# A change to a kernel

A Trainium2 kernel in raw Bass. Each change is traced through the code before it is run; then its result is given, and at the end why.

## The inputs

The reference program's inputs, by name, type and shape:

~~~text
x: float32 [3125, 128]
src: int32 [103125]
dst: int32 [103125]
edge_attr_32: float32 [103125, 32]
L0_gnn_Wq: float32 [256, 128]
L0_gnn_bq: float32 [256]
L0_gnn_Wk: float32 [256, 128]
L0_gnn_bk: float32 [256]
L0_gnn_Wv: float32 [256, 128]
L0_gnn_bv: float32 [256]
L0_gnn_We: float32 [256, 32]
L0_gnn_Wskip: float32 [128, 128]
L0_gnn_bskip: float32 [128]
L0_gnn_ln1_g: float32 [128]
L0_gnn_ln1_b: float32 [128]
L0_gnn_W1: float32 [256, 128]
L0_gnn_b1: float32 [256]
L0_gnn_W2: float32 [128, 256]
L0_gnn_b2: float32 [128]
L0_gnn_ln2_g: float32 [128]
L0_gnn_ln2_b: float32 [128]
L1_gnn_W0: float32 [128, 256]
L1_gnn_as0: float32 [4, 64]
L1_gnn_ad0: float32 [4, 64]
L1_gnn_b0: float32 [256]
L1_gnn_W1: float32 [256, 256]
L1_gnn_as1: float32 [4, 64]
L1_gnn_ad1: float32 [4, 64]
L1_gnn_b1: float32 [256]
L1_gnn_W2: float32 [256, 128]
L1_gnn_as2: float32 [4, 32]
L1_gnn_ad2: float32 [4, 32]
L1_gnn_b2: float32 [128]
L2_gnn_base_w_src: float32 [128, 128]
L2_gnn_spline_w_src: float32 [128, 128, 11]
L2_gnn_base_w_dst: float32 [128, 128]
L2_gnn_spline_w_dst: float32 [128, 128, 11]
L2_gnn_double_attn: float32 [1, 4, 32]
L2_gnn_bias: float32 [128]
L2_gnn_prelu_a: float32 []
L3_gnn_Wq: float32 [4, 128, 32]
L3_gnn_Wk: float32 [4, 128, 32]
L3_gnn_Wv: float32 [4, 128, 32]
~~~

## The kernel

This version passes the check below. Parts that the changes do not touch are left out, as marked.

~~~python
from contextlib import ExitStack
import numpy as np
import concourse.bass as bass
from concourse import mybir
F32 = mybir.dt.float32
I32 = mybir.dt.int32
BF16 = mybir.dt.bfloat16
ALU = mybir.AluOpType
ACT = mybir.ActivationFunctionType
X = mybir.AxisListType.X
P = 128
N = 3125
# ... lines 13 to 17 left out
G = 5
NG = NB // G
# ... lines 20 to 22 left out
GE = 2 * P
CT = 24
GC = CT // 2
NGR = (E + NB * (GE - 1)) // GE
SIZES = [GC] * 34 + [7, 6, 6]
NCH = len(SIZES)
BASE = [sum(SIZES[:k]) for k in range(NCH + 1)]
# ... lines 30 to 34 left out
QK = 4
QN = QK * P
RING = 3
OWN_AT = NCH % RING * CT
SLOTS = RING * GC
HALO = GE + 2
EPAIRS = E + 1 + GE + 2
ROW = CT + 2
# ... lines 43 to 50 left out
    def sb(self, name, shape, dt=F32, stack=None):
        return (stack or self.keep).enter_context(self.nc.sbuf_tensor(name, shape, dt))
    def dram(self, name, shape, dt=F32):
        return self.nc.dram_tensor(name, shape, dt, kind="Internal").ap()
class Phase:
# ... lines 56 to 65 left out
    def sb(self, name, shape, dt=F32):
        return self.stack.enter_context(self.nc.sbuf_tensor(f"{self.name}_{name}", shape, dt))
    def ps(self, name, shape, dt=F32):
        return self.stack.enter_context(self.nc.psum_tensor(f"{self.name}_{name}", shape, dt))
# ... lines 70 to 81 left out
class Chain:
    def __init__(self, eng, sem, steps=None):
        self.eng, self.sem, self.steps, self.k, self.base, self.first = eng, sem, steps, 0, 0, steps is None
        self.fixed = steps is not None
    def begin(self, i):
        if self.fixed:
            assert self.k in (0, self.steps), self.k
            self.base = i * self.steps
        elif isinstance(i, int):
            self.base, self.first = 0, True
        else:
            if self.first:
                self.steps = self.k
            self.base, self.first = i * self.steps, False
        self.k = 0
    def link(self, ins):
        self.k += 1
        ins.then_inc(self.sem, 1)
        self.eng.wait_ge(self.sem, self.base + self.k)
# ... lines 101 to 105 left out
def reuse(eng, sem, i, per_step=1):
    if not (isinstance(i, int) and i == 0):
        eng.wait_ge(sem, i * per_step)
# ... lines 109 to 111 left out
def bcast(ap, shape, axis):
    return ap.unsqueeze(axis).to_broadcast(shape)
def prepare(c, T, x_in, heads_in, dst_rows, pairs, W, table, spare):
    nc = c.nc
    ph = Phase(c, "prep")
# ... lines 117 to 126 left out
    before = ph.sb("before", [NB, 1])
# ... lines 128 to 150 left out
    gp = ph.sb("gp", [P, QK, HALO, 2], I32)
    dstf = ph.sb("dstf", [P, QK, HALO])
    spare = spare.rearrange("p b f -> p (b f)")
# ... lines 154 to 161 left out
    pt = ph.ps("pt", [P, 8, 512])
    node_in = NodeIn(c, T, ph, pt, W, table, spare[:, 2 * QK * GE + QK * (GE + 1):])
# ... lines 164 to 167 left out
    with nc.Block() as block:
        @block.gpsimd
        def _(g):
# ... lines 171 to 174 left out
            g.memset(T.ident[:], 0.0).then_inc(s("blank"), 1)
# ... lines 176 to 191 left out
        def _(sp):
            sp.dma_start(heads_i[:], heads_in.partition_broadcast(NB)).then_inc(s("heads_in"), 16)
            sp.wait_ge(s("x_pad"), 1)
            sp.dma_start(T.xs[:, 0:NB - 1, :],
                         x_in[0:(NB - 1) * P, :].rearrange("(b p) f -> p b f", p=P)).then_inc(s("x_in"), 16)
            sp.dma_start(T.xs[0:N - (NB - 1) * P, NB - 1, :], x_in[(NB - 1) * P:N, :]).then_inc(s("x_in"), 16)
# ... lines 198 to 208 left out
            for h in range(4):
                sp.dma_start(T.pen[h * ROW:h * ROW + CT, 0:FULL, :],
                             d_pen[0:FULL * CT, :].rearrange("(c t) e -> t c e", t=CT)).then_inc(s("pen_in"), 16)
                for k in SHORT:
                    sp.dma_start(T.pen[h * ROW:h * ROW + 2 * SIZES[k], k, :],
                                 d_pen[2 * BASE[k]:2 * BASE[k + 1], :]).then_inc(s("pen_in"), 16)
            sp.wait_ge(s("meta_out"), 16)
            sp.dma_start(meta_row[:], d_meta.rearrange("q o -> (q o)").unsqueeze(0)).then_inc(s("meta_in"), 16)
            sp.wait_ge(s("pen_in"), 64 * (1 + len(SHORT)))
            sp.wait_ge(s("meta_in"), 16)
            sp.wait_ge(s("rel_out"), 16)
# ... lines 220 to 230 stand in the diff
                    bank = 5 + (2 * n + u) % 3
                    if 2 * n + u >= 2:
                        pe.wait_ge(s("cols"), 2 * n + u - 2)
# ... lines 234 to 247 stand in the diff
            ch.begin(0)
            v.memset(T.xs[:, NB - 1, :], 0.0).then_inc(s("x_pad"), 1)
            v.memset(T.ones[:], 1.0)
            v.memset(T.one[:], 1.0)
# ... lines 252 to 259 left out
            v.tensor_copy(by_head(T.turn)[:, :, 1:ROW], by_head(T.ident)[:, :, 0:ROW - 1])
            v.tensor_copy(by_head(T.turn)[:, :, 0], by_head(T.ident)[:, :, ROW - 1])
            v.tensor_copy(qid[:], i_grp[:])
            v.wait_ge(s("heads_in"), 16)
            ch.link(v.tensor_copy(heads[:], heads_i[:]))
# ... lines 265 to 270 stand in the diff
            ch.link(v.scalar_tensor_tensor(begin[:], tile_f[:], float(P), inside[:], ALU.mult, ALU.add))
            v.tensor_copy(beginB[:], begin[:].to_broadcast([NB, P])).then_inc(s("beginB"), 1)
            v.memset(S[:, NB:NB + 1], float(E))
            v.wait_ge(s("begin_ps"), 1)
            ch.link(v.tensor_copy(S[:, 0:NB], pt[:, 7, 0:NB]))
            ch.link(v.tensor_tensor(cnt[:], S[:, 1:NB + 1], S[:, 0:NB], ALU.subtract))
            ch.link(v.tensor_scalar(cnt[:], cnt[:], float(GE - 1), None, ALU.add))
# ... lines 278 to 283 left out
            ch.link(v.scalar_tensor_tensor(D[:], qst[:], -float(GE), S[:, 0:NB], ALU.mult, ALU.add))
            v.tensor_copy(dD[:, 0:1], D[:, 0:1])
            ch.link(v.tensor_tensor(dD[:, 1:NB], D[:, 1:NB], D[:, 0:NB - 1], ALU.subtract))
            v.tensor_reduce(blk1[:], ge[:], X, ALU.add)
            ch.link(v.tensor_tensor(geD[:], ge[:], bcast(dD[:], [P, QK, NB], 1), ALU.mult))
            ch.link(v.tensor_reduce(e0r[:], geD[:], X, ALU.add))
            ch.link(v.scalar_tensor_tensor(e0[:], qid[:], float(GE), e0r[:], ALU.mult, ALU.add))
            ch.link(v.tensor_scalar(e0[:], e0[:], float(E), None, ALU.min))
            v.tensor_copy(e0i[:], e0[:]).then_inc(s("e0i"), 1)
            v.tensor_scalar(blk128[:], blk1[:], -1.0, float(P), ALU.add, ALU.mult)
# ... lines 294 to 303 stand in the diff
                            ).then_inc(s("relf"), 1)
            v.wait_ge(s("relf"), 1)
            v.tensor_scalar(rel_b[:], relf[:], 255.0, None, ALU.min).then_inc(s("rel_b"), 1)
            v.tensor_copy(srcf[:], gp[:, :, 1:GE + 1, 0]).then_inc(s("srcf"), 1)
            ch.link(v.tensor_tensor(newf[:], dstf[:, :, 1:GE + 2], dstf[:, :, 0:GE + 1], ALU.not_equal))
            v.tensor_scalar(penf[:], newf[:], LOW, None, ALU.mult).then_inc(s("penf"), 1)
            v.tensor_scalar(later, newf[:, :, 0:GE], 0.0, NEG, ALU.is_equal, ALU.mult).then_inc(s("later"), 1)
            v.wait_ge(s("penf"), 1)
            for u in range(2):
# ... lines 313 to 328 stand in the diff
            for k in SHORT:
                v.tensor_copy(firsts[:, 1, k:k + 1], meta_row[:, BASE[k]:BASE[k] + 1, 0])
            v.tensor_copy(firsts[:, 1, 0:FULL], meta_row[:, 0:BASE[FULL], 0].rearrange("p (c g) -> p c g", g=GC)[:, :, 0]
                          ).then_inc(s("firsts"), 1)
            for d in range(2):
                at = 1 - d
                whole = meta_row[:, 0:BASE[FULL], 2 + 2 * d:4 + 2 * d].rearrange("p (c g) o -> p c g o", g=GC)
                v.tensor_copy(T.pent[:, 0:FULL, d, at:CT + at].rearrange("p c (g u) -> p c g u", u=2), whole)
                for k in SHORT:
                    n = 2 * SIZES[k]
                    v.tensor_copy(T.pent[:, k, d, at:n + at].rearrange("p (g u) -> p g u", u=2),
                                  meta_row[:, BASE[k]:BASE[k + 1], 2 + 2 * d:4 + 2 * d])
                    v.memset(T.pent[:, k, d, n + at:CT + at], 0.0)
# ... lines 342 to 354 stand in the diff
    ph = Phase(c, name)
    s = ph.sem
    gat, conv, dot, gatv2 = [kind == k for k in ("gat", "conv", "dot", "gatv2")]
    HT = H * ROW
    kept = ring
    ring = ph.sb("ring", [P, RING, CT, W]) if kept is None else kept.rearrange("p (r t) w -> p r t w", r=RING)
    if conv:
        rel_row = ph.sb("rel_row", [P, RB, RG, 2 * P], BF16)
        ohT = ph.sb("ohT", [P, OHB, 2, P], BF16)
        offT = ph.sb("offT", [P, OHB, 2 * P], BF16)
    else:
# ... lines 366 to 372 stand in the diff
    ex_ps = ph.ps("ex_ps", [P, 4 if conv else EXB, 512])
    sc_ps = ph.ps("sc_ps", [P, SCB, 512])
    mx_ps = ph.ps("mx_ps", [P, 512])
    if gatv2:
# ... lines 377 to 382 left out
    else:
        low = ph.sb("low", [P, HT])
# ... lines 385 to 389 left out
        passes = ph.sb("passes", [1, 2, HT])
        pen = ph.sb("pen", [HT, P + 1])
        V_T, ROWS, INTO, WHOLE, DELTA = 0, P, 352, 360, 480
        row_of = lambda d: mx_ps[0:1, ROWS + d * HT:ROWS + (d + 1) * HT]
    by_head = lambda ap: ap.rearrange("p (h t) -> p h t", h=H)
    tiles_of = lambda ap: by_head(ap)[:, :, 0:CT]
    if gat:
        ex_sum = ph.sb("ex_sum", [P, CT, 8])
        sums = ph.sb("sums", [P, HT])
        leaky = ph.sb("leaky", [P, HT])
# ... lines 400 to 406 stand in the diff
        raw = spare[:, 4 * P:4 * P + HT]
    if conv:
        spare = T.xs[:].rearrange("p b f -> p (b f)")
        junk = spare[:, 0:4 * W].rearrange("p (u h w) -> p u h w", u=2, h=H)
        msgs = spare[:, 4 * W:4 * W + 4 * F].rearrange("p (b u f) -> p b u f", b=2, u=2)
        oh = spare[:, 4 * W + 4 * F:4 * W + 4 * F + OHB * GE].rearrange("p (b u e) -> p b u e", b=OHB, u=2)
        p_sb = spare[:, NB * P - RING * HT:].rearrange("p (r t) -> p r t", r=RING)
# ... lines 414 to 418 left out
    with nc.Block() as block:
        @block.gpsimd
        def _(gp):
            for ch in range(NCH):
                r = ch % RING
                gp.wait_ge(s("ix"), ch + 1)
                for g in range(SIZES[ch]):
                    if ch >= RING:
                        gp.wait_ge(s("scat"), BASE[ch - RING] + g + 1)
# ... lines 428 to 435 left out
        def _(sp):
            def landed(ch):
                for g in range(SIZES[ch]):
                    sp.wait_ge(s(f"got{ch % RING * GC + g}"), 32 * (ch // RING) + 32)
# ... lines 440 to 445 left out
            def attributes(ch, r, g):
                n = BASE[ch] + g
                first = sp.value_load(T.e0[0:1, bass.ds(n, 1)], min_val=0, max_val=E)
                if ch >= RING:
                    sp.wait_ge(s("scat"), BASE[ch - RING] + g + 1)
# ... lines 451 to 472 left out
            def own_rows(i, to):
                sp.dma_start(to[:, i * G:(i + 1) * G, :], rows_of(table, i)).then_inc(s("own_in"), 16)
# ... lines 475 to 503 left out
            if kept is not None:
                for i in range(NG):
                    sp.wait_ge(s("scat"), BASE[NCH - RING + ((i + 1) * G - 1) // CT + 1])
# ... lines 507 to 524 left out
        def _(v):
# ... lines 526 to 586 left out
            def messages(i, r, g):
                if conv:
                    return
                if g == 0:
                    v.wait_ge(s("p"), (2 if gat else 1) * (i + 1))
                rows = ring[:, r, 2 * g:2 * g + 2, :]
                if gatv2:
                    rows = rows.rearrange("p u (h c) -> p u h c", h=H)
                    val = rows[:, :, :, 0:C]
                    v.tensor_tensor(val, val, rows[:, :, :, C:].to_broadcast([P, 2, H, C]), ALU.mult
# ... lines 597 to 603 stand in the diff
                block_of = v.value_load(T.blk[0:1, bass.ds(m, 1)], min_val=0, max_val=NB - 1)
                v.wait_ge(s("scat"), m + 1)
                v.nop(nofuse=True)
                v.wait_ge(s("added"), m + SCB)
                here = acc[:, bass.ds(block_of, 1), :].rearrange("p o f -> p (o f)")
                v.tensor_tensor(here, here, sc_ps[:, m % SCB, 0:F], ALU.add).then_inc(s("added"), 1)
            def shrink_sums(ch):
                v.wait_ge(s("shrink"), ch + 1)
                block_of = v.value_load(T.blk[0:1, bass.ds(BASE[ch], 1)], min_val=0, max_val=NB - 1)
                v.nop(nofuse=True)
                v.wait_ge(s("added"), BASE[ch] + SCB)
# ... lines 615 to 617 left out
                else:
                    here = acc[:, bass.ds(block_of, 1), :].rearrange("p o (h c) -> p (o h) c", h=H)
                    v.tensor_tensor(here, here, bcast(shrink[:], [P, H, F // H], 2), ALU.mult).then_inc(s("shrunk"), 1)
                v.wait_ge(s("shrunk"), ch + 1)
            def node_maxima(ch, r, at):
# ... lines 623 to 625 left out
                if at == -1:
                    mc.begin(ch)
                    if ct < CT:
                        for of in [leaky[:], own[:]] if gat else []:
                            v.memset(by_head(of)[:, :, ct:CT], LOW)
                        v.memset(by_head(lg[:, r if conv else 0, :])[:, :, ct:CT], LOW).then_inc(s("short"), 1)
                        v.wait_ge(s("short"), ch - FULL + 1)
                    if gat:
                        v.wait_ge(s("chunk_in"), ch + 1)
                        v.wait_ge(s("ex"), BASE[ch + 1])
# ... lines 636 to 651 left out
                    if dot:
                        v.wait_ge(s("logits"), BASE[ch + 1])
# ... lines 654 to 678 left out
                if at == 7:
# ... lines 680 to 682 left out
                    if gat:
                        v.tensor_tensor(low_own[:], own[:], maxima, ALU.subtract).then_inc(s("low"), 1)
                    v.tensor_tensor(low[:], base, maxima, ALU.subtract).then_inc(s("low"), 1)
                    v.tensor_tensor(delta[:], by_head(runs[:, 0, 0:HT])[:, :, 0], by_head(maxima[0:1])[:, :, 0],
                                    ALU.subtract).then_inc(s("delta"), 1)
# ... lines 688 to 694 left out
            def all_maximum(ch, at):
                if at == -1:
# ... lines 697 to 700 left out
                    v.wait_ge(s("logits"), BASE[ch + 1])
# ... lines 702 to 714 left out
                if at == 3:
                    v.wait_ge(s("delta_all"), ch + 1)
                    v.nop(nofuse=True)
                    v.tensor_copy(T.level[:, ch, :], mx_ps[:, P:P + 2]).then_inc(s("low"), 1)
# ... lines 719 to 750 left out
            v.memset(acc, 0.0).then_inc(s("added"), SCB)
# ... lines 752 to 761 left out
            v.wait_ge(s("added"), NGR + SCB)
        @block.tensor
        def _(pe):
            def expand(i, r, g, use):
# ... lines 766 to 779 left out
                if gat:
                    for u in range(2):
                        t = 2 * g + u
                        at = t % 12 * 24
# ... lines 784 to 801 left out
            def scatter(i, r, g):
# ... lines 803 to 810 left out
                pe.wait_ge(s("msg"), m + 1)
# ... lines 812 to 817 left out
            def node_maxima(ch, r, at):
                if at == 0:
                    if conv:
                        pe.wait_ge(s("logits"), 2 * BASE[ch + 1])
# ... lines 822 to 827 left out
                    pe.transpose(mx_ps[0:HT, V_T:V_T + P], lg[:, r if conv else 0, :], T.ident[:]).then_inc(s("v_T"), 1)
                if at == 2:
# ... lines 830 to 832 left out
                    pe.transpose(row_of(1), bwd[:, 0:1], T.ident[0:HT, 0:HT]).then_inc(s("rows_T"), 1)
# ... lines 834 to 839 left out
                if at == 6:
                    pe.wait_ge(s("whole"), ch + 1)
                    pe.nop(nofuse=True)
                    pe.transpose(mx_ps[:, WHOLE:WHOLE + HT], whole[:], T.ident[0:HT, 0:HT]).then_inc(s("whole_T"), 1)
# ... lines 844 to 848 left out
            def all_maximum(ch, at):
                if at == 0:
                    pe.wait_ge(s("by_v"), ch + 1)
                    pe.nop(nofuse=True)
                    pe.transpose(mx_ps[0:1, 0:P], top1[:], T.ident[:]).then_inc(s("v_T"), 1)
# ... lines 854 to 878 left out
        def _(a):
            def turned_one_hot(i, g):
# ... lines 881 to 885 left out
                a.activation(offT[:, n % OHB, :], rel_row[:, n // RG % RB, n % RG, :], ACT.Abs, bias=T.pid[:],
                             scale=-1.0).then_inc(s("offT"), 1)
# ... lines 888 to 892 left out
                a.activation(ohT[:, n % OHB].rearrange("p u e -> p (u e)"), offT[:, n % OHB, :], ACT.Relu, bias=T.one[:],
                             scale=-1.0).then_inc(s("ohT"), 1)
            def messages(i, r, g):
# ... lines 896 to 900 left out
                for u in range(2):
                    t = 2 * g + u
                    for h in range(H):
                        last = a.activation(msgs[:, m % 2, u, h * W:(h + 1) * W], ring[:, r, t, :], ACT.Copy,
                                            scale=p_sb[:, r, h * ROW + t:h * ROW + t + 1])
                last.then_inc(s("msg"), 1)
            def widened(n):
# ... lines 908 to 911 left out
                a.copy(ohT[:, n % 2], turned[:, n // RG % RB, n % RG]).then_inc(s("ohT"), 1)
            def indices(ch, r):
                a.copy(ixb[:, r, 0:2 * SIZES[ch]], T.src[:, bass.ds(2 * BASE[ch], 2 * SIZES[ch])]).then_inc(s("ix"), 1)
            def tile_passes(ch):
                a.copy(pen[:], T.pen[0:HT, bass.ds(ch, 1), :].rearrange("p o e -> p (o e)")).then_inc(s("passes"), 1)
# ... lines 917 to 919 left out
            def weights(ch, r):
                ct = 2 * SIZES[ch]
                if gat:
                    a.wait_ge(s("low"), 2 * ch + 1)
                    a.nop(nofuse=True)
                    q_at = ring[:, r, 0:ct, :].rearrange("p t (h c) -> p h t c", h=H)[:, :, :, C + 1]
                    a.activation(q_at, tiles_in(low_own[:], ct), ACT.Exp).then_inc(s("p"), 1)
                    a.wait_ge(s("low"), 2 * ch + 2)
                else:
                    a.wait_ge(s("low"), ch + 1)
                a.nop(nofuse=True)
                if gatv2:
                    a.activation(ring[:, r, 0:ct, :].rearrange("p t (h c) -> p t h c", h=H)[:, :, :, C],
                                 lg[:, 0, 0:H * ct].rearrange("p (t h) -> p t h", h=H), ACT.Exp,
# ... lines 934 to 940 stand in the diff
                    tile_passes(ch + 1)
            def shrinks(ch):
                a.wait_ge(s("shrink_log"), ch + 1)
                a.nop(nofuse=True)
                a.activation(shrink[:], shrink_log[:], ACT.Exp).then_inc(s("shrink"), 1)
# ... lines 946 to 966 left out
class Dense:
    def __init__(self, c, T, name, acc=None, ph=None, pt=None):
        self.c, self.T, self.nc = c, T, c.nc
        self.ph = ph or Phase(c, name)
        self.s, self.sb = self.ph.sem, self.ph.sb
        self.pt = self.ph.ps("pt", [P, 8, 512]) if pt is None else pt
# ... lines 973 to 977 left out
    def group(self, ap, i):
        return ap[:, bass.ds(i * G, G)]
    def hT_slot(self, j):
        return self.pt[:, 5 + j // 4, (j % 4) * P:(j % 4) * P + P]
    def norm_vector(self, v, ch, i, src, out, tag, relu=False, gain=None, shift=None):
        s, small, cen, stats, mv = self.s, self.small, self.cen, self.stats, self.mv
        for j in range(G):
            last = v.bn_stats(out=stats[:, j, :], in_=src[:, j, :])
        ch.link(last)
        v.nop(nofuse=True)
        for j in range(G):
            last = v.bn_aggr(out=mv[:, j, :], in_=stats[:, j, :])
        ch.link(last)
        v.tensor_scalar(small[:, 1, :], mv[:, :, 1], LN_EPS, None, ALU.add).then_inc(s(f"{tag}_var"), 1)
        if gain is None:
            v.tensor_tensor(cen[:], src, bcast(mv[:, :, 0], [P, G, P], 2), ALU.subtract)
        else:
            for j in range(G):
                v.scalar_tensor_tensor(cen[:, j, :], src[:, j, :], mv[:, j, 0:1], gain[:], ALU.subtract, ALU.mult)
        v.wait_ge(s(f"{tag}_std"), i + 1)
        ch.link(v.reciprocal(small[:, 2, :], small[:, 2, :]))
        for j in range(G):
            rstd = small[:, 2, j:j + 1]
            if gain is None:
                last = v.tensor_scalar(out[:, j, :], cen[:, j, :], rstd, 0.0, ALU.mult, ALU.max)
            else:
                last = v.scalar_tensor_tensor(out[:, j, :], cen[:, j, :], rstd, shift[:], ALU.mult, ALU.add)
        return last
    def norm_scalar(self, a, i, tag):
        a.wait_ge(self.s(f"{tag}_var"), i + 1)
        a.activation(self.small[:, 2, :], self.small[:, 1, :], ACT.Sqrt).then_inc(self.s(f"{tag}_std"), 1)
def rows_of(table, i, n=G):
    return table[bass.ds(i * (G * P), n * P), :].rearrange("(b p) w -> p b w", p=P)
class NodeIn:
    def __init__(self, c, T, ph, pt, W, table, spare):
# ... lines 1013 to 1074 stand in the diff
        v.tensor_tensor(prod[:, side], w[:, :, 0:HC], bcast(vec[:], [P, parts, HC], 1), ALU.mult
                        ).then_inc(s("w_prod"), 1)
    v.wait_ge(s("w_prod"), 2)
    for side in range(2):
        v.tensor_reduce(w[:, :, HC + side * heads:HC + (side + 1) * heads],
                        prod[:, side].rearrange("p m (h c) -> p m h c", h=heads), X, ALU.add).then_inc(s("w_full"), 1)
def in_three(eng, sem, parts, x, rest, base=0):
    eng.tensor_copy(parts(0), x).then_inc(sem, 1)
    eng.wait_ge(sem, base + 1)
    eng.tensor_tensor(rest, x, parts(0), ALU.subtract).then_inc(sem, 1)
    eng.wait_ge(sem, base + 2)
    eng.tensor_copy(parts(1), rest).then_inc(sem, 1)
    eng.wait_ge(sem, base + 3)
    eng.tensor_tensor(rest, rest, parts(1), ALU.subtract).then_inc(sem, 1)
    eng.wait_ge(sem, base + 4)
    eng.tensor_copy(parts(2), rest).then_inc(sem, 1)
# ... lines 1091 to 1099 left out
def node_after_conv(c, T, W, acc, table):
    H, C, HC = 2, 160, 256
    ph = Phase(c, "conv_out")
    s, sb = ph.sem, ph.sb
    pt = ph.ps("pt", [P, 8, 512])
# ... lines 1105 to 1129 left out
    with c.nc.Block() as block:
        @block.gpsimd
        def _(gp):
            gp.memset(T.xs[:, NB - 1, :], 0.0).then_inc(s("x_pad"), 1)
            gp.wait_ge(s("weights_in"), 16 * n_loads)
            gp.wait_ge(s("x_in"), 32)
            for i in range(NG):
# ... lines 1137 to 1139 left out
                gp.wait_ge(s("h1"), i + 1)
                gp.tensor_tensor(h1b[:], h1[:], bcast(vecs["b2"][:], [P, G, P], 1), ALU.add).then_inc(s("h1b"), 1)
        @block.sync
        def _(sp):
            for k, (n, _) in names.items():
                sp.dma_start(w[k][:], W[n]).then_inc(s("weights_in"), 16)
            for k, t in vecs.items():
                sp.dma_start(t[:], W[vec_of[k]].partition_broadcast(P)).then_inc(s("weights_in"), 16)
            sp.dma_start(w0[:, 0, 0:HC], W["L1_W0"]).then_inc(s("weights_in"), 16)
            sp.dma_start(T.xs[:, 0:NB - 1, :], W["x"][0:(NB - 1) * P, :].rearrange("(b p) f -> p b f", p=P)
                         ).then_inc(s("x_in"), 16)
            sp.wait_ge(s("x_pad"), 1)
            sp.dma_start(T.xs[0:N - (NB - 1) * P, NB - 1, :], W["x"][(NB - 1) * P:N, :]).then_inc(s("x_in"), 16)
            for i in range(NG):
                sp.wait_ge(s("rows"), i + 1)
                sp.dma_start(rows_of(table, i), rows[:].rearrange("p g h c -> p g (h c)")).then_inc(s("rows_out"), 16)
            sp.wait_ge(s("rows_out"), 16 * NG)
        @block.vector
        def _(v):
            ch = Chain(v, s("dve"))
            ch.begin(0)
            def attention(i):
# ... lines 1162 to 1166 left out
                v.tensor_tensor(att[:, :, 0:66].rearrange("p g (h c) -> p g h c", h=H), mine[:, :, :, P:],
                                bcast(rden[:], [P, G, H, 33], 3), ALU.mult).then_inc(s("agg"), 1)
# ... lines 1169 to 1217 left out
            v.wait_ge(s("weights_in"), 16 * n_loads)
            v.tensor_tensor(passing[:], w["wskip"][:], T.ident[:], ALU.add).then_inc(s("passing"), 1)
# ... lines 1220 to 1231 left out
        def _(pe):
# ... lines 1233 to 1270 left out
            def turn_h(i):
# ... lines 1272 to 1274 left out
                pe.transpose(pt[:, 6, P:2 * P], h[:, 4, :], T.ident[:]).then_inc(s("hT_ps"), 1)
# ... lines 1276 to 1280 left out
            pe.wait_ge(s("weights_in"), 16 * n_loads)
# ... lines 1282 to 1300 left out
        def _(a):
# ... lines 1302 to 1304 left out
            def take_sums(i):
# ... lines 1306 to 1308 left out
                a.copy(attT[:], pt[0:67, 0:G, 2 * P:3 * P]).then_inc(s("aggT"), 1)
            def next_h(i):
                a.wait_ge(s("shift3"), i + 1)
                for j in range(G):
                    last = a.activation(h[:, j, :], T.xs[:, i * G + j, :], ACT.Relu, bias=shift3[:, j:j + 1],
                                        scale=std[:, 2, j:j + 1])
# ... lines 1315 to 1322 left out
            def take_rows(i):
                a.wait_ge(s("xp_ps"), i + 1)
                reuse(a, s("rows_out"), i, 16)
                a.copy(ab[:, blocks(i), :], pt[:, 3:8, HC:HC + 8]).then_inc(s("ab"), 1)
                a.copy(rows[:, :, :, 65], pt[:, 3:8, HC:HC + 4])
                a.copy(rows[:, :, :, 0:64], pt[:, 3:8, 0:HC].rearrange("p g (h c) -> p g h c", h=4)).then_inc(s("rows"), 1)
            a.wait_ge(s("one"), 1)
            for k in range(NG + 1):
                if k < NG:
                    take_sums(k)
                if k:
# ... lines 1334 to 1336 left out
                    a.wait_ge(s("hT_ps"), k)
                    a.copy(hT[:, 0:4, :], pt[:, 7, :].rearrange("p (g n) -> p g n", g=4))
                    a.copy(hT[:, 4, :], pt[:, 6, P:2 * P]).then_inc(s("hT"), 1)
                if k < NG:
# ... lines 1341 to 1343 left out
                    a.copy(h1T[:, 4, :], pt[:, 1, 0:P]).then_inc(s("h1T"), 1)
# ... lines 1345 to 1357 left out
def node_between_gats(c, T, W, name, bias_n, w_n, as_n, ad_n, HC, acc, ring, table):
    H, C = 4, 64
    CO = HC // H
    ph = Phase(c, name)
    s, sb = ph.sem, ph.sb
    pt = ph.ps("pt", [P, 8, 512])
# ... lines 1364 to 1379 left out
    with c.nc.Block() as block:
        @block.sync
        def _(sp):
            sp.dma_start(w[:, :, 0:HC], W[w_n]).then_inc(s("weights_in"), 16)
            for k, t in vecs.items():
                sp.dma_start(t[:], W[vec_of[k]].partition_broadcast(P)).then_inc(s("weights_in"), 16)
# ... lines 1386 to 1401 left out
        def _(v):
            ch = Chain(v, s("dve"))
            ch.begin(0)
            def divided(i):
# ... lines 1406 to 1411 left out
                v.tensor_tensor(o[:, i % 2].rearrange("p g (h c) -> p g h c", h=H), here[:, :, :, 0:C],
                                bcast(rden[:], [P, G, H, C], 3), ALU.mult).then_inc(s("o"), 1)
# ... lines 1414 to 1483 left out
def node_kan(c, T, W, acc, own, table, att):
    H, C = 4, 32
    HC = H * (C + 1)
    ph = Phase(c, "kan")
    s, sb = ph.sem, ph.sb
    pt = ph.ps("pt", [P, 8, 512])
# ... lines 1490 to 1510 left out
    with c.nc.Block() as block:
# ... lines 1512 to 1521 left out
        def _(gp):
# ... lines 1523 to 1531 left out
            for n in range(NG * G):
# ... lines 1533 to 1535 left out
                gp.wait_ge(s("square1"), n + 1)
                gp.tensor_tensor(cube1[:, n % 2], cube1[:, n % 2], near1[:, n % 2], ALU.mult).then_inc(s("cube1"), 1)
        @block.vector
        def _(v):
# ... lines 1540 to 1576 left out
            def splines(n):
# ... lines 1578 to 1580 left out
                v.tensor_tensor(feat[:, n % 3], cube2[:, n % 3], cube1[:, n % 2], ALU.subtract).then_inc(s("splines"), 1)
# ... lines 1582 to 1585 left out
            v.wait_ge(s("weights_in"), 48)
# ... lines 1587 to 1605 left out
        def _(pe):
            def turn(i):
# ... lines 1608 to 1611 left out
                last.then_inc(s("hT_ps"), 1)
# ... lines 1613 to 1630 left out
        def _(a):
            ch = Chain(a, s("act"))
            ch.begin(0)
            def next_h(i):
                a.wait_ge(s("shift"), i + 1)
                for j in range(G):
                    last = a.activation(T.hs[:, i * G + j, :], T.xs[:, i * G + j, :], ACT.Relu, bias=shift[:, j:j + 1],
                                        scale=std[:, j:j + 1])
# ... lines 1639 to 1642 left out
            def features(i):
                a.wait_ge(s("hT_ps"), i + 1)
                reuse(a, s("silu"), i)
                a.copy(hT[:, 0:512], pt[:, 5, :])
                a.copy(hT[:, 512:], pt[:, 6, 0:P]).then_inc(s("hT"), 1)
                a.wait_ge(s("hT"), i + 1)
                a.activation(ex[:], hT[:], ACT.Exp, scale=-1.0).then_inc(s("ex"), 1)
# ... lines 1650 to 1652 left out
            def squares(n):
# ... lines 1654 to 1657 left out
                a.activation(cube2[:, n % 3], near2[:, n % 3], ACT.Square, scale=6.0 ** -0.5).then_inc(s("square2"), 1)
                a.wait_ge(s("near1"), n + 1)
                a.activation(cube1[:, n % 2], near1[:, n % 2], ACT.Square, scale=(4.0 / 6.0) ** 0.5).then_inc(s("square1"), 1)
            def results(i):
# ... lines 1662 to 1664 left out
                a.copy(rows[:], pt[:, 0:G, 0:HC]).then_inc(s("both"), 1)
# ... lines 1666 to 1681 left out
def node_after_kan(c, T, W, acc, table):
    H, C = 4, 32
    d = Dense(c, T, "kan_out", acc)
    s, pt = d.s, d.pt
# ... lines 1686 to 1705 left out
    with c.nc.Block() as block:
        @block.sync
        def _(sp):
            sp.dma_start(w[:], W["L3_w"]).then_inc(s("weights_in"), 16)
            sp.dma_start(bias[:], W["L2_bias"].partition_broadcast(P)).then_inc(s("weights_in"), 16)
            sp.dma_start(slope[:], W["L2_prelu_a"].partition_broadcast(P)).then_inc(s("weights_in"), 16)
            for i in range(NG):
                sp.wait_ge(s("qvk"), i + 1)
                sp.dma_start(rows_of(table, i), rows[:, i % 2]).then_inc(s(f"qvk_out{i % 2}"), 16)
# ... lines 1715 to 1717 left out
        def _(v):
# ... lines 1719 to 1733 left out
            v.wait_ge(s("weights_in"), 48)
            for i in range(NG):
# ... lines 1736 to 1746 left out
                d.norm_vector(v, ch, i, x3[:], h[:], "ln").then_inc(s("h"), 1)
        @block.tensor
        def _(pe):
            pe.wait_ge(s("weights_in"), 48)
            for i in range(NG):
# ... lines 1752 to 1755 left out
                last.then_inc(s("hT_ps"), 1)
# ... lines 1757 to 1761 left out
        def _(a):
            a.wait_ge(s("one"), 2)
            a.wait_ge(s("rise"), 1)
            a.activation(part[:], rise[:], ACT.Exp).then_inc(s("part"), 1)
            d.norm_scalar(a, 0, "ln")
            for i in range(NG):
                a.wait_ge(s("hT_ps"), i + 1)
                a.copy(hT[:], pt[:, 0:G, 3 * P:4 * P]).then_inc(s("hT"), 1)
# ... lines 1770 to 1775 left out
                a.copy(rows[:, i % 2, :, 0:P], pt[:, 0:G, 0:P]).then_inc(s("qvk"), 1)
    d.ph.close()
def node_out(c, T, acc, out):
    H, C = 4, 32
    ph = Phase(c, "out")
# ... lines 1781 to 1786 left out
    with c.nc.Block() as block:
        @block.vector
        def _(v):
# ... lines 1790 to 1795 left out
            v.tensor_tensor(res[:], T.xs[:], o[:], ALU.add).then_inc(s("res"), 1)
# ... lines 1797 to 1806 left out
def build(nc, A, out):
    c = Ctx(nc)
    T = Tables()
    T.ident = c.sb("ident", [P, P])
    T.ones = c.sb("ones", [1, P])
    T.iota = c.sb("iota", [P, P])
    T.turn = c.sb("turn", [4 * ROW, 4 * ROW])
    T.pid = c.sb("pid", [P, 1])
    T.one = c.sb("one", [P, 1])
    T.xs = c.sb("xs", [P, NB, P])
    T.hs = c.sb("hs", [P, NB, P])
    T.src = c.sb("src", [P, 2 * QN], I32)
    T.rel = c.sb("rel", [P, 2 * QN])
    T.flag = c.sb("flag", [P, 2 * QN])
    T.blk = c.sb("blk", [1, QN], I32)
    T.e0 = c.sb("e0", [1, QN], I32)
    T.chosen = c.sb("chosen", [P, NCH])
    T.first = c.sb("first", [P, NCH])
    T.level = c.sb("level", [P, NCH, 2])
    T.pen = c.sb("pen", [4 * ROW, NCH + 1, P + 1])
    T.pent = c.sb("pent", [1, NCH + 1, 2, ROW])
    T.nd24 = c.sb("nd24", [P, NB, 24], BF16)
    T.d_rel = c.dram("d_rel", [QN, GE], BF16)
    T.d_turned = c.dram("d_turned", [-(-NGR // RG), P, RG * GE], BF16)
    T.d_plain = c.dram("d_plain", [-(-NGR // RG), P, RG * GE])
# ... lines 1832 to 1835 left out
    T.nd322 = c.sb("nd322", [P, NB, 3 * 322], BF16, stack=nodes)
# ... lines 1837 to 1844 left out
    for n, after in (("gat0", ("mid0", "L1_b0", "L1_W1", "L1_as1", "L1_ad1", 256)),
                     ("gat1", ("mid1", "L1_b1", "L1_W2", "L1_as2", "L1_ad2", 128))):
# ... lines 1847 to 1850 left out
    spare = acc[:, NB * 136:].rearrange("p (b f) -> p b f", f=136)
    message_pass(c, T, "gat2", "gat", 4, 32, 136, 136, tab[136], T.nd24[:], sums_of(136), own_to=spare)
    T.nd = c.sb("nd", [P, NB, 132])
# ... lines 1854 to 1859 left out
def arrange(inputs):
# ... lines 1861 to 1867 left out
    dst_r = np.full((EROWS * P,), NO_NODE, dst.dtype)
    dst_r[:E] = dst
    ea = np.zeros((E + GE, 32), a["edge_attr_32"].dtype)
    ea[:E] = a["edge_attr_32"]
# ... lines 1872 to 1878 stand in the diff
           "L0_web": np.concatenate([np.concatenate([a["L0_gnn_We"].T.reshape(32, 2, P), a["L0_gnn_bv"].reshape(1, 2, P)],
                                                    axis=0).transpose(1, 0, 2).reshape(66, P),
                                     a["L0_gnn_bskip"].reshape(1, P)], axis=0),
           "L0_WskipT": a["L0_gnn_Wskip"].T,
           "L0_W1T": a["L0_gnn_W1"].T, "L0_b1": a["L0_gnn_b1"].reshape(2, P).T,
           "L0_W2T": a["L0_gnn_W2"].T.reshape(2, P, P).transpose(1, 0, 2), "L0_b2": a["L0_gnn_b2"],
           "L0_ln1_g": a["L0_gnn_ln1_g"], "L0_ln1_b": a["L0_gnn_ln1_b"],
           "L0_ln2_g": a["L0_gnn_ln2_g"], "L0_ln2_b": a["L0_gnn_ln2_b"],
           "L1_W0": a["L1_gnn_W0"], "L1_as0": a["L1_gnn_as0"].reshape(-1), "L1_ad0": a["L1_gnn_ad0"].reshape(-1),
# ... lines 1888 to 1912 left out
~~~

## The check

Each version is built for the chip and then run in the instruction-level simulator with its race detector on. The run must end, and the outputs must be finite and agree with the reference within bounds. A version can fail by a data race, a semaphore race, a deadlock, NaN or inf, wrong values, a read of memory that it has not written, or a refusal by the build. The simulator fills memory that was never written with NaN and refuses most reads of bytes that still belong to an earlier tile.

## Change 1, to the kernel above

~~~diff
--- before.py
+++ after.py
@@ -220,11 +220,12 @@
             sp.wait_ge(s("x_in"), 32)
         @block.tensor
         def _(pe):
+            node_in.fold_tensor(pe)
             pe.wait_ge(s("masks"), 1)
             pe.wait_ge(s("beginB"), 1)
             pe.transpose(pt[:, 7, 0:NB], beginB[:], T.ident[0:NB, 0:NB]).then_inc(s("begin_ps"), 1)
-            pe.wait_ge(s("weights_in"), 48)
-            node_in.tensor(pe, 0)
+            for i in range(3):
+                node_in.tensor(pe, i)
             for n, (tag, of) in enumerate((("relf", relf), ("srcf", srcf), ("later", later))):
                 pe.wait_ge(s(tag), 1)
                 for u in range(2):
@@ -234,14 +235,13 @@
                     for k in range(QK):
                         last = pe.transpose(pt[:, bank, k * P:(k + 1) * P], of[:, k, u * P:(u + 1) * P], T.ident[:])
                     last.then_inc(s("cols_ps"), 1)
-            node_in.tensor(pe, 1)
+            node_in.tensor(pe, 3)
             pe.wait_ge(s("firsts"), 1)
             pe.wait_ge(s("cols"), 6)
             pe.matmul(pt[:, 5, 0:NCH], T.ones[:], firsts[:, 0, :], start=True, stop=True).then_inc(s("firsts_ps"), 1)
             pe.wait_ge(s("firsts"), 2)
             pe.matmul(pt[:, 6, 0:NCH], T.ones[:], firsts[:, 1, :], start=True, stop=True).then_inc(s("firsts_ps"), 1)
-            for i in range(2, NG):
-                node_in.tensor(pe, i)
+            node_in.tensor(pe, 4)
         @block.vector
         def _(v):
             ch = Chain(v, s("dve"))
@@ -265,6 +265,11 @@
             ch.link(v.tensor_scalar(junk[:], heads[:], j128[0:NB, :], 0.0, ALU.is_lt, ALU.add, accum_out=before[:]))
             ch.link(v.tensor_scalar(tile_f[:], before[:], -1.0, 0.0, ALU.add, ALU.max))
             v.tensor_copy(tile_i[:], tile_f[:]).then_inc(s("tile_ready"), 1)
+            in_ch = Chain(v, s("dve_in"))
+            node_in.widen_vector(v)
+            v.wait_ge(s("x_in"), 32)
+            node_in.norm(v, in_ch, 0)
+            node_in.norm(v, in_ch, 1)
             v.wait_ge(s("row_in"), 16)
             ch.link(v.tensor_copy(row_f[:], row_i[:]))
             ch.link(v.tensor_scalar(junk[:, 0:P], row_f[:], j128[0:NB, :], 0.0, ALU.is_lt, ALU.add, accum_out=inside[:]))
@@ -294,10 +299,10 @@
             v.tensor_scalar(meta[:, :, 0], blk1[:], -1.0, None, ALU.add).then_inc(s("meta"), 1)
             ch.link(v.tensor_copy(meta[:, :, 1], e0[:]))
             v.nop(nofuse=True).then_inc(s("meta"), 1)
-            in_ch = Chain(v, s("dve_in"))
-            v.wait_ge(s("x_in"), 32)
-            v.wait_ge(s("weights_in"), 48)
-            node_in.vector(v, in_ch, 0)
+            node_in.td_vector(v, 0)
+            node_in.norm(v, in_ch, 2)
+            node_in.td_vector(v, 1)
+            node_in.norm(v, in_ch, 3)
             v.wait_ge(s("edges_in"), QK * 16)
             ch.link(v.tensor_copy(dstf[:], gp[:, :, :, 1]))
             v.tensor_tensor(relf[:], dstf[:, :, 1:GE + 1], bcast(blk128[:], [P, QK, GE], 2), ALU.subtract
@@ -313,16 +318,18 @@
                 v.tensor_reduce(meta[:, :, 2 + u], penf[:, :, u * P:u * P + P], X, ALU.min).then_inc(s("meta"), 1)
                 v.tensor_reduce(meta[:, :, 4 + u], penf[:, :, u * P + 1:u * P + P + 1], X, ALU.min
                                 ).then_inc(s("meta"), 1)
+            node_in.norm(v, in_ch, 4)
+            node_in.td_vector(v, 2)
             for n, tab in enumerate((T.rel, T.src, T.flag)):
                 for u in range(2):
                     v.wait_ge(s("cols_ps"), 2 * n + u + 1)
                     v.tensor_copy(cols(tab[:], u), pt[:, 5 + (2 * n + u) % 3, :]).then_inc(s("cols"), 1)
-            node_in.vector(v, in_ch, 1)
             v.wait_ge(s("cols"), 6)
             for k in SHORT:
                 v.tensor_copy(firsts[:, 0, k:k + 1], T.rel[0:1, 2 * BASE[k]:2 * BASE[k] + 1])
             v.tensor_copy(firsts[:, 0, 0:FULL], T.rel[0:1, 0:FULL * CT].rearrange("p (c t) -> p c t", t=CT)[:, :, 0]
                           ).then_inc(s("firsts"), 1)
+            node_in.td_vector(v, 3)
             v.wait_ge(s("meta_in"), 16)
             v.tensor_copy(T.blk[:], meta_row[:, :, 0])
             v.tensor_copy(T.e0[:], meta_row[:, :, 1])
@@ -342,13 +349,32 @@
             v.wait_ge(s("firsts_ps"), 2)
             v.tensor_copy(T.first[:], pt[:, 6, 0:NCH])
             v.tensor_scalar(T.chosen[:], pt[:, 5, 0:NCH], T.pid[:], None, ALU.is_equal).then_inc(s("chosen"), 1)
-            for i in range(2, NG):
-                node_in.vector(v, in_ch, i)
+            node_in.td_vector(v, 4)
         @block.scalar
         def _(a):
-            for i in range(NG):
-                node_in.scalar(a, i)
-            a.wait_ge(s("h_out"), 16 * NG)
+            node_in.fold_scalar(a)
+            node_in.norm_scalar(a, 0)
+            node_in.norm_scalar(a, 1)
+            node_in.turned_scalar(a, 0)
+            node_in.first_scalar(a, 0)
+            node_in.norm_scalar(a, 2)
+            node_in.turned_scalar(a, 1)
+            node_in.first_scalar(a, 1)
+            node_in.norm_scalar(a, 3)
+            node_in.turned_scalar(a, 2)
+            node_in.second_scalar(a, 0)
+            node_in.norm_scalar(a, 4)
+            node_in.second_scalar(a, 1)
+            node_in.first_scalar(a, 2)
+            node_in.turned_scalar(a, 3)
+            node_in.second_scalar(a, 2)
+            node_in.first_scalar(a, 3)
+            node_in.turned_scalar(a, 4)
+            node_in.second_scalar(a, 3)
+            node_in.first_scalar(a, 4)
+            node_in.second_scalar(a, 4)
+            for k in range(2):
+                a.wait_ge(s(f"h_out{k}"), 16 * len(range(k, NG, 2)))
     ph.close()
 def message_pass(c, T, name, kind, H, C, W, F, table, nd, acc, attr=None, att=None, ring=None, own_to=None):
     nc = c.nc
@@ -366,7 +392,7 @@
         turned = ph.sb("turned", [P, RB, RG, 2, P], BF16)
         ohT = None if gat else ph.sb("ohT", [P, 2, 2, P])
         plain = ph.sb("plain", [P, RB, RG, 2, P])
-    EXB, SCB = {"gat": (2, 4), "conv": (2, 3), "dot": (3, 3), "gatv2": (3, 3)}[kind]
+    EXB, SCB = {"gat": (2, 3), "conv": (2, 3), "dot": (3, 3), "gatv2": (3, 3)}[kind]
     ixb = ph.sb("ixb", [P, RING, CT], I32)
     lg = ph.sb("lg", [P, RING if conv else 1, HT])
     shrink = ph.sb("shrink", [P, H])
@@ -400,7 +426,9 @@
         own = ph.sb("own", [P, HT])
         low_own = ph.sb("low_own", [P, HT])
     if not gatv2:
-        p_sb = None if conv else ph.sb("p_sb", [P, RING, HT])
+        p_ps = ph.ps("p_ps", [P, 2, 512]) if gat else None
+        p_sb = ph.sb("p_sb", [P, RING, HT]) if dot else None
+        p_of = lambda ch, r: p_ps[:, ch % 2, 0:HT] if gat else p_sb[:, r, :]
     if dot:
         spare = T.flag[:]
         prod = spare[:, 0:4 * P].rearrange("p (b u f) -> p b u f", b=2, u=2)
@@ -597,7 +625,7 @@
                                     ).then_inc(s("msg"), 1)
                     return
                 val = rows[:, :, W - F:].rearrange("p u (h c) -> p u h c", h=H)[:, :, :, 0:C + 1]
-                w = tiles_of(p_sb[:, r, :]).rearrange("p h t -> p t h")[:, 2 * g:2 * g + 2, :]
+                w = tiles_of(p_of(i, r)).rearrange("p h t -> p t h")[:, 2 * g:2 * g + 2, :]
                 v.tensor_tensor(val, val, bcast(w, [P, 2, H, C + 1], 3), ALU.mult).then_inc(s("msg"), 1)
             def add(i, g):
                 m = BASE[i] + g
@@ -934,7 +962,9 @@
                                  bias=T.level[:, ch, 0:1]).then_inc(s("p"), 1)
                     a.activation(shrink[:, 0:1], T.level[:, ch, 1:2], ACT.Exp).then_inc(s("shrink"), 1)
                 else:
-                    a.activation(p_sb[:, r, :], low[:], ACT.Exp).then_inc(s("p"), 1)
+                    if gat and ch > 1:
+                        a.wait_ge(s("msg"), BASE[ch - 1])
+                    a.activation(p_of(ch, r), low[:], ACT.Exp).then_inc(s("p"), 1)
                 if ch + RING < NCH:
                     indices(ch + RING, r)
                 if not gatv2:
@@ -1013,62 +1043,85 @@
         self.d = Dense(c, T, "in", ph=ph, pt=pt)
         self.T, self.W, self.s, self.pt, self.table = T, W, ph.sem, pt, table
         sb = ph.sb
-        self.h = spare[:, 0:G * P].rearrange("p (g f) -> p g f", g=G)
-        self.wq, self.bq, self.kx = sb("wq", [P, 2 * P]), sb("bq", [P, 2]), sb("kx", [P, 2, 161])
-        self.qT = spare[:, G * P:3 * G * P].rearrange("p (g m f) -> p g m f", g=G, m=2)
-        self.rest = spare[:, 3 * G * P:3 * G * P + G * 322].rearrange("p (g f) -> p g f", g=G)
+        self.wq, self.bq, self.kx = sb("wq", [P, 2, P]), sb("bq", [P, 2]), sb("kx", [P, 2, 161])
+        self.m, self.b = sb("m", [P, 322]), sb("b", [P, 322])
+        self.h = spare[:, 0:2 * G * P].rearrange("p (k g f) -> p k g f", k=2, g=G)
+        self.rest = spare[:, 2 * G * P:2 * G * (P + 322)].rearrange("p (k g f) -> p k g f", k=2, g=G)
+        at = 2 * G * (P + 322)
+        self.bq_wide = spare[:, at:at + 2 * P].rearrange("p (h f) -> p h f", h=2)
     def weights(self, sp):
-        for t, w in ((self.wq, "L0_WqT"), (self.bq, "L0_bq"), (self.kx, "L0_kx")):
+        for t, w in ((self.wq, "L0_Wq"), (self.bq, "L0_bq"), (self.kx, "L0_kx")):
             sp.dma_start(t[:], self.W[w]).then_inc(self.s("weights_in"), 16)
-    def vector(self, v, ch, i):
-        s, d = self.s, self.d
-        reuse(v, s("h_out"), i, 16)
-        reuse(v, s("hT_ps"), i)
-        d.norm_vector(v, ch, i, d.group(self.T.xs, i), self.h[:], "ln").then_inc(s("h"), 1)
-        v.wait_ge(s("qT_ps"), i + 1)
-        for m in range(2):
-            last = v.tensor_scalar(self.qT[:, :, m, :], self.pt[:, 0:G, (1 + m) * P:(2 + m) * P], self.bq[:, m:m + 1],
-                                   float(P) ** -0.5, ALU.add, ALU.mult)
-        last.then_inc(s("qT"), 1)
-        v.wait_ge(s("td_first"), i + 1)
-        reuse(v, s("td_third"), i)
-        v.tensor_tensor(self.rest[:], self.pt[:, 0:G, 0:322], self.td_part(i, 0), ALU.subtract).then_inc(s("td"), 1)
     def td_part(self, i, j):
         return self.T.nd322[:, i * G:(i + 1) * G, j * 322:(j + 1) * 322]
+    def widen_vector(self, v):
+        v.wait_ge(self.s("weights_in"), 48)
+        v.tensor_copy(self.bq_wide, bcast(self.bq[:], [P, 2, P], 2)).then_inc(self.s("bq_wide"), 1)
+    def fold_tensor(self, pe):
+        s, pt = self.s, self.pt
+        pe.wait_ge(s("weights_in"), 48)
+        for h in range(2):
+            pe.matmul(pt[:, 0, h * 161:(h + 1) * 161], self.wq[:, h, :], self.kx[:, h, :], start=True, stop=True)
+        pe.wait_ge(s("bq_wide"), 1)
+        for h in range(2):
+            last = pe.matmul(pt[:, 1, h * 161:(h + 1) * 161], self.bq_wide[:, h, :], self.kx[:, h, :], start=True, stop=True)
+        last.then_inc(s("m_ps"), 1)
+    def fold_scalar(self, a):
+        s, pt = self.s, self.pt
+        a.wait_ge(s("m_ps"), 1)
+        a.activation(self.m[:], pt[:, 0, 0:322], ACT.Copy, scale=float(P) ** -0.5)
+        a.activation(self.b[:], pt[:, 1, 0:322], ACT.Copy, scale=float(P) ** -0.5).then_inc(s("m"), 1)
+    def norm(self, v, ch, i):
+        s, d = self.s, self.d
+        if i > 1:
+            v.wait_ge(s(f"h_out{i % 2}"), 16 * (i // 2))
+            v.wait_ge(s("hT_ps"), i - 1)
+        d.norm_vector(v, ch, i, d.group(self.T.xs, i), self.h[:, i % 2], "ln").then_inc(s("h"), 1)
+    def td_vector(self, v, i):
+        s = self.s
+        v.wait_ge(s("td_ps"), i + 1)
+        if i > 1:
+            v.wait_ge(s("td_third"), i - 1)
+        v.tensor_tensor(self.rest[:, i % 2], self.pt[:, 0:G, 0:322], bcast(self.b[:], [P, G, 322], 1), ALU.add
+                        ).then_inc(s("td"), 1)
     def gpsimd(self, gp, i):
         s = self.s
+        rest = self.rest[:, i % 2]
+        gp.wait_ge(s("td_first"), i + 1)
+        gp.tensor_tensor(rest, rest, self.td_part(i, 0), ALU.subtract).then_inc(s("td_rest"), 1)
         gp.wait_ge(s("td_second"), i + 1)
-        gp.tensor_tensor(self.td_part(i, 2), self.rest[:], self.td_part(i, 1), ALU.subtract).then_inc(s("td_third"), 1)
+        gp.tensor_tensor(self.td_part(i, 2), rest, self.td_part(i, 1), ALU.subtract).then_inc(s("td_third"), 1)
     def tensor(self, pe, i):
         s, pt = self.s, self.pt
         pe.wait_ge(s("h"), i + 1)
+        if i:
+            pe.wait_ge(s("td"), i)
+        else:
+            pe.wait_ge(s("m"), 1)
         for j in range(G):
-            last = pe.transpose(pt[:, j, 0:P], self.h[:, j, :], self.T.ident[:])
+            last = pe.transpose(pt[:, j, 0:P], self.h[:, i % 2, j, :], self.T.ident[:])
         last.then_inc(s("hT_ps"), 1)
         pe.wait_ge(s("hT"), i + 1)
         for j in range(G):
-            for m in range(2):
-                last = pe.matmul(pt[:, j, (1 + m) * P:(2 + m) * P], self.wq[:, m * P:(m + 1) * P], self.T.hs[:, i * G + j, :],
-                                 start=True, stop=True)
-        last.then_inc(s("qT_ps"), 1)
-        pe.wait_ge(s("qT"), i + 1)
-        for j in range(G):
-            for m in range(2):
-                last = pe.matmul(pt[:, j, m * 161:(m + 1) * 161], self.qT[:, j, m, :], self.kx[:, m, :],
-                                 start=True, stop=True)
+            last = pe.matmul(pt[:, j, 0:322], self.T.hs[:, i * G + j, :], self.m[:], start=True, stop=True)
         last.then_inc(s("td_ps"), 1)
-        pe.wait_ge(s("td"), i + 1)
-    def scalar(self, a, i):
-        s, d, pt = self.s, self.d, self.pt
-        d.norm_scalar(a, i, "ln")
+    def norm_scalar(self, a, i):
+        s = self.s
+        self.d.norm_scalar(a, i, "ln")
         a.wait_ge(s("h"), i + 1)
-        a.dma_start(rows_of(self.table, i), self.h[:]).then_inc(s("h_out"), 16)
+        a.dma_start(rows_of(self.table, i), self.h[:, i % 2]).then_inc(s(f"h_out{i % 2}"), 16)
+    def turned_scalar(self, a, i):
+        s, pt = self.s, self.pt
         a.wait_ge(s("hT_ps"), i + 1)
         a.copy(self.T.hs[:, i * G:(i + 1) * G, :], pt[:, 0:G, 0:P]).then_inc(s("hT"), 1)
-        a.wait_ge(s("td_ps"), i + 1)
-        a.copy(self.td_part(i, 0), pt[:, 0:G, 0:322]).then_inc(s("td_first"), 1)
+    def first_scalar(self, a, i):
+        s = self.s
         a.wait_ge(s("td"), i + 1)
-        a.copy(self.td_part(i, 1), self.rest[:]).then_inc(s("td_second"), 1)
+        a.copy(self.td_part(i, 0), self.rest[:, i % 2]).then_inc(s("td_first"), 1)
+    def second_scalar(self, a, i):
+        s = self.s
+        a.wait_ge(s("td_rest"), i + 1)
+        a.copy(self.td_part(i, 1), self.rest[:, i % 2]).then_inc(s("td_second"), 1)
 def project_weights(v, s, w, HC, a_src, a_dst, prod, heads=4):
     parts = w.shape[1]
     for side, vec in enumerate((a_src, a_dst)):
@@ -1872,7 +1925,7 @@
     heads2 = lambda w: w.reshape(2, P, -1).transpose(1, 0, 2)
     out = {"x": a["x"],
            "heads": dst_r[::P], "dst_rows": dst_r.reshape(EROWS, P), "pairs": pairs, "attr": ea,
-           "L0_WqT": a["L0_gnn_Wq"].T, "L0_bq": a["L0_gnn_bq"].reshape(2, P).T,
+           "L0_Wq": a["L0_gnn_Wq"].reshape(2, P, P).transpose(1, 0, 2), "L0_bq": a["L0_gnn_bq"].reshape(2, P).T,
            "L0_kx": np.concatenate([heads2(a["L0_gnn_Wk"]), heads2(a["L0_gnn_We"]),
                                     heads2(a["L0_gnn_bk"].reshape(-1, 1))], axis=2),
            "L0_WvT": a["L0_gnn_Wv"].T,
~~~

### Trace

1. Hunks in order.
- PE queue of `prepare`: `fold_tensor` first (banks 0, 1), `node_in.tensor` 0 to 2 before the column transposes, 3 after them, 4 last.
- Vector queue: `widen_vector`, `norm` 0 and 1 early; `td_vector` 0, `norm` 2, `td_vector` 1, `norm` 3; then `norm` 4, `td_vector` 2; `td_vector` 3 and 4 later.
- Scalar queue: a hand-unrolled order; semaphores `h_out0`, `h_out1`.
- `message_pass`: gat `SCB` 4 to 3; weights move from `p_sb` to `p_ps` [P, 2, 512]; `messages` and `weights` use `p_of`; a new `msg` wait.
- `NodeIn`: tiles `m`, `b`, `bq_wide`, two slots of `h` and `rest`; semaphores `m_ps`, `m`, `bq_wide`, `td_rest`.
- `arrange`: `L0_Wq` replaces `L0_WqT`.

2. Is the fold the same algebra? The old path had `qT[c,n] = (sum_f Wq[c,f] h[n,f] + bq[c]) / sqrt(P)`, then a product with `kx[c,:]`. `reshape(2, P, P).transpose(1, 0, 2)` gives [c, head, f], so `wq[:, h, :]` as stationary has K = c, M = f. `matmul` yields M[f,:] = sum_c Wq[c,f] kx[c,:], written to columns h*161 of bank 0. `bq_wide[:, h, :]` repeats bq[c] over 128 columns, so bank 1 holds sum_c bq[c] kx[c,:] on every partition. Both copies scale by `float(P) ** -0.5`. The last matmul has stationary hs[f, n] and moving m[f, 322]: the required result, with b added in `td_vector`. Values agree.

3. Do the two starts in one bank hurt? Head 1's start clears written-bits but not data (Trainium skill, PSUM page), and neither group accumulates afterwards. Columns 0:161 and 161:322 are disjoint and 322 fits one bank. Closed.

4. Who orders the fold's readers? PE waits `weights_in` 48 and `bq_wide` 1. Scalar waits `m_ps` 1 and increments `m` on the second of two activations in its FIFO. `tensor(0)` waits `m` 1 before overwriting banks 0 to 4 and before reading `m`. `td_vector(0)` waits `td_ps` 1, which follows `m` 1, so `b` is written. Closed.

5. `h` slots. `norm(2)` waits `h_out0` 16 and `hT_ps` 1; `norm(3)` waits `h_out1` 16 and `hT_ps` 2; `norm(4)` waits `h_out0` 32 and `hT_ps` 3. Store 2 is issued only after `h` 3, hence after the vector engine saw `h_out0` 16, so two stores never share a semaphore in flight. Final waits: 48 and 32, matching stores 0, 2, 4 and 1, 3. Closed by the parity names.

6. `small` across adjacent norms: Sqrt i+1 writes `small[:, 2, :]` only after `norm_scalar(i)` passed `h` i+1, the last read of rstd. `cen` is reused after the bn_stats link of the next norm. Closed.

7. `rest` slots. For each i: vector writes, scalar copies first (`td` i+1), GpSimd subtracts in place (`td_first`), scalar copies second (`td_rest`), GpSimd writes third (`td_second`). `td_vector(2)` waits `td_third` 1, (3) waits 2, (4) waits 3; each follows every reader of its slot. GpSimd's two subtractions touch SBUF only, and the scalar round trip through `td_second` provides the completion wait between them.

8. PSUM banks 0 to 4: `tensor(i)` waits `td` i before its transposes, so bank reads of step i-1 are over. Its matmul over columns 0:322 waits `hT` i+1, after the scalar copy. Meanwhile banks 5 to 7 carry columns. Vector reads bank 7 after `begin_ps`, while `tensor(0)` writes 0 to 4. The next bank 7 write waits `srcf`, later than that read in vector order. No collision.

9. Can the four queues cycle? By hand:
- norm 0 and 1 need Sqrt 0 and 1, behind `fold_scalar`, which needs PE's fold and `bq_wide`; `widen_vector` precedes norm 0.
- `td_vector(0)` needs PE tensor 0 and `turned_scalar(0)`, which follows norm_scalar 1: available.
- norm 2 needs Sqrt 2, behind `first_scalar(0)` with `td` 1: available.
- `td_vector(1)` needs `turned_scalar(1)`, behind `h` 3: norm 2 precedes it.
- norm 3 needs Sqrt 3 behind `td` 2: available.
- norm 4 needs `hT_ps` 3, and PE tensor 2 has `h` 3 and `td` 2. Sqrt 4 sits behind `turned_scalar(2)` and `second_scalar(0)`, which needs GpSimd's `td_rest` 1.
- `td_vector(2)` needs `hT` 3 and `td_third` 1, both from the same predecessors.

10. Later trips: PE column transposes wait `cols` values 0 to 4, supplied after `td_vector(2)`. Tensor 3 needs `h` 4, `td` 3 and `turned_scalar(3)`, behind `second_scalar(1)` and `first_scalar(2)`. `td_vector(3)` then clears. `firsts` 1 is already sent; `firsts` 2 follows `meta_in`; tensor 4 follows, needing `td` 4 and `turned_scalar(4)` behind `first_scalar(3)`. `td_vector(4)` is the last. No cycle in printed lines.

11. GpSimd's position is omitted. It must reach `gpsimd(0)` before norm 4 completes, so a hidden earlier wait on `cols` would hang. Likewise, the issue point of `weights` on sync is hidden; a wait on `e0i` before it would hang, since `widen_vector` now precedes that. Nothing printed shows either.

12. Space in `spare`: offset 2*4*256 + 4*257 = 3076. Need 10*(128+322) + 256 = 4756, end 7832 floats, against 6606 before. The backing size is omitted; a conv accumulator of 25*322 = 8050 would hold it, but that is an inference. `m` and `b` add 2576 bytes; the SBUF total cannot be formed.

13. gat PSUM: ex 2 + sc 3 + mx 1 + p 2 = 8 banks, each partition full at 16 KiB. It fits exactly. HT = 4*26 = 104 fp32, within a bank. ScalarE may write fp32 there. The vector product has `val` in SBUF and `w` in PSUM, so one PSUM input: legal.

14. Slot reuse of `p_ps`. `weights(2)` waits `msg` BASE[1] = 12, all of chunk 0. Middle, chunk 20 waits BASE[19] = 228, chunks 0 to 18. Last, chunk 36 waits BASE[35] = 415, chunks 0 to 34. Vector reads chunk ch after `p` 2*(ch+1), while scalar may write only the other bank. No collision. Could the wait hang? Messages of ch-2 need only earlier weights and gathered rows; gat has no `ohT` for scalar to widen. The interleave is omitted.

15. `SCB` 3: slot `m % SCB`, `added` starts at SCB, end wait `NGR + SCB`; all printed uses are parametric. Scatter's wait and the add lag are omitted. For conv, `p_of` reads `p_sb` late, after its assignment; its uses return or index `r` as before. dot keeps its tile.

16. Weighing: no printed fault was found. The riskiest new access is the scalar write to `p_ps[:, ch % 2]`, closed by `a.wait_ge(s("msg"), BASE[ch - 1])`. Remaining doubt is a hang through the hidden GpSimd or sync order, then the hidden length of `spare`. The forecast is a pass.

Verdict before the run: it passes the check (chance of passing: 80 in 100).

### Result

The version passed the check. It also gave the right result on a Trainium2 chip.

## Why change 1 passed

A near version failed with a semaphore race:

~~~text
SemaphoreRace: DVE (I-373) waits for semaphore $181 prep_h_out >= 16, which can be met by Activation (I-523) (incremented it to 16) and also by Activation (I-527) (incremented it to 32): on hardware the wait may pass after either.
~~~

From that version to this one:

~~~diff
--- before.py
+++ after.py
@@ -374,5 +374,6 @@
             node_in.first_scalar(a, 4)
             node_in.second_scalar(a, 4)
-            a.wait_ge(s("h_out"), 16 * NG)
+            for k in range(2):
+                a.wait_ge(s(f"h_out{k}"), 16 * len(range(k, NG, 2)))
     ph.close()
 def message_pass(c, T, name, kind, H, C, W, F, table, nd, acc, attr=None, att=None, ring=None, own_to=None):
@@ -1074,5 +1075,5 @@
         s, d = self.s, self.d
         if i > 1:
-            v.wait_ge(s("h_out"), 16 * (i - 1))
+            v.wait_ge(s(f"h_out{i % 2}"), 16 * (i // 2))
             v.wait_ge(s("hT_ps"), i - 1)
         d.norm_vector(v, ch, i, d.group(self.T.xs, i), self.h[:, i % 2], "ln").then_inc(s("h"), 1)
@@ -1109,5 +1110,5 @@
         self.d.norm_scalar(a, i, "ln")
         a.wait_ge(s("h"), i + 1)
-        a.dma_start(rows_of(self.table, i), self.h[:, i % 2]).then_inc(s("h_out"), 16)
+        a.dma_start(rows_of(self.table, i), self.h[:, i % 2]).then_inc(s(f"h_out{i % 2}"), 16)
     def turned_scalar(self, a, i):
         s, pt = self.s, self.pt
~~~

The most fragile place is the reuse of the two-slot `h`. Vector runs `norm` 0 and 1 without waiting for a store, and Scalar issues both stores in `norm_scalar(0)` and `norm_scalar(1)`. Both can be in flight when Vector reaches the wait of `norm(2)`, before it rewrites slot 0, so that wait must not pass on store 1's increments before store 0 has landed.

`v.wait_ge(s(f"h_out{i % 2}"), 16 * (i // 2))` keeps it right. For i = 2 and 3 the value is 16, on `h_out0` and `h_out1`; for i = 4 it is 32 on `h_out0`. Store 2 is issued only after `h` reaches 3, and `norm(2)` has passed `h_out0` 16 by then. Each semaphore therefore has at most one store in flight.

The near version waited on the shared `h_out` with `16 * (i - 1)`, which is 16 for `norm(2)`. Its message says I-523 (to 16) and I-527 (to 32) can both meet `prep_h_out >= 16`; these are likely stores 0 and 1.

The rule is in the message and in the Trainium skill's DMA page: engines finish independently, so two stores sharing a semaphore can reach 16 before either has fully landed; a wait that counts only one of them needs one semaphore per in-flight slot. The earlier kernel shared `h_out` safely, because its single `h` and `reuse(v, s("h_out"), i, 16)` finished each store before the next was issued.

The trace in hindsight. The forecast was right. Step 5 decided it: it derived "two stores never share a semaphore in flight" from the `h` and `h_out0` waits, and its values 16, 16, 32 and final 48, 32 recount correctly.

Step 10 is false in "wait `cols` values 0 to 4". The wait is `2 * n + u - 2` for indices 2 to 5, so the values are 0 to 3; the absence of a cycle still stands.

Step 16 ranked another access as riskiest, though the near version broke at step 5's place. Steps 11, 12 and 14 left doubts on omitted lines: GpSimd and sync order, the length of `spare`, and the message interleave. The passing build and run, with the right result on the chip, settle those for this version.

To carry over. When one buffer becomes two slots and two DMA stores can be in flight, check that no wait guarding a slot can be met by increments it does not count, as with one semaphore per slot and the value recomputed for each trip.
